# A change to a kernel

A Trainium2 kernel in Tile for eight cores. Each change is traced through the code before it is run; then its result is given, and at the end why.

## The inputs

From the reference program:

~~~python
kernel_name = 'mk_decoder_preln_d1_seqx_r4_683c66'
~~~

The reference program's inputs, by name, type and shape, before any split over the cores:

~~~text
x: bfloat16 [32, 128, 256]
ctx_1024: bfloat16 [32, 128, 256]
L0_attn_Wq: bfloat16 [256, 256]
L0_attn_bq: bfloat16 [256]
L0_attn_Wk: bfloat16 [256, 256]
L0_attn_bk: bfloat16 [256]
L0_attn_Wv: bfloat16 [256, 256]
L0_attn_bv: bfloat16 [256]
L0_attn_Wo: bfloat16 [256, 256]
L0_attn_bo: bfloat16 [256]
L0_xattn_Wq: bfloat16 [256, 256]
L0_xattn_Wk: bfloat16 [256, 256]
L0_xattn_Wv: bfloat16 [256, 256]
L0_ffn_w1_w: bfloat16 [1024, 256]
L0_ffn_w1_s: bfloat16 [1024]
L0_ffn_w2_w: bfloat16 [1024, 256]
L0_ffn_w2_s: bfloat16 [1024]
L0_ffn_h1_w: bfloat16 [1024, 1024]
L0_ffn_h1_s: bfloat16 [1024]
L0_ffn_h2_w: bfloat16 [1024, 1024]
L0_ffn_h2_s: bfloat16 [1024]
L0_ffn_w3_w: bfloat16 [256, 1024]
L0_ffn_w3_s: bfloat16 [256]
~~~

## The kernel

This version passes the check below.

~~~python
from contextlib import ExitStack
from concourse import mybir
F32 = mybir.dt.float32
BF16 = mybir.dt.bfloat16
ACT = mybir.ActivationFunctionType
ALU = mybir.AluOpType
AX = mybir.AxisListType
ENG = mybir.EngineType
GROUPS = [list(range(8))]
EIGHT = ("core_a", "core_b", "hbm")
NB = 4
CARRY = 2
LOW, HIGH = 1e-20, 1e20
def input_shard_spec():
    rows = (EIGHT, None)
    vec = (EIGHT,)
    return {
        "x": (EIGHT, None, None),
        "ctx_1024": (EIGHT, None, None),
        "L0_ffn_w1_w": rows,
        "L0_ffn_w2_w": rows,
        "L0_ffn_h1_w": rows,
        "L0_ffn_h2_w": rows,
        "L0_ffn_w3_w": rows,
        "L0_ffn_w1_s": vec,
        "L0_ffn_w2_s": vec,
        "L0_ffn_h1_s": vec,
        "L0_ffn_h2_s": vec,
        "L0_ffn_w3_s": vec,
    }
ON_DVE = {
    ("aT", 1), ("aT", 3), ("cT", 0), ("cT", 2), ("kT", 3), ("kT1", 3), ("x3T", 2), ("xT2", 0), ("xT2", 1),
    ("xT2", 2), ("xT2", 3),
}
MASKS = ["ddds", "dddp", "ddpp", "dppp"]
X2_POOL = {1}
GATE_POOL = set()
V_BIAS = ["e", "e", "v", "p"]
ODD_ACT = {0}
SPLIT = {0}
SEQUENCE = [
    4, 2, 47, 3, 48, 49, 5, 50, 7, 6, 0, 9, 51, 8, 118, 52, 53, 119, 1, 10, 120, 185, 54, 121, 253, 58, 55, 186, 62,
    254, 187, 122, 59, 188, 56, 63, 40, 60, 123, 57, 41, 13, 124, 61, 111, 64, 189, 14, 65, 255, 125, 67, 112, 80,
    69, 42, 66, 215, 113, 126, 246, 70, 147, 43, 68, 114, 71, 247, 72, 44, 17, 127, 73, 74, 115, 11, 18, 75, 15, 76,
    12, 256, 129, 77, 16, 128, 178, 257, 78, 131, 179, 79, 45, 285, 19, 130, 20, 81, 35, 46, 183, 82, 258, 36, 259,
    132, 83, 190, 37, 264, 84, 191, 38, 85, 21, 137, 265, 86, 196, 39, 22, 192, 266, 184, 87, 133, 135, 23, 88, 251,
    193, 24, 134, 89, 136, 252, 90, 25, 138, 91, 139, 140, 141, 92, 142, 30, 26, 94, 143, 144, 93, 197, 145, 95,
    146, 97, 98, 194, 96, 148, 99, 27, 149, 100, 31, 101, 150, 116, 102, 248, 28, 117, 151, 103, 180, 32, 29, 260,
    152, 104, 153, 105, 181, 106, 195, 33, 261, 107, 154, 198, 249, 199, 182, 155, 108, 202, 156, 109, 204, 157,
    203, 110, 205, 158, 321, 200, 262, 317, 322, 201, 159, 323, 318, 329, 161, 324, 319, 206, 207, 208, 330, 209,
    325, 320, 160, 34, 210, 331, 338, 162, 211, 212, 163, 339, 332, 326, 333, 263, 327, 267, 268, 328, 213, 271,
    334, 275, 214, 340, 272, 250, 273, 216, 269, 164, 274, 335, 217, 336, 270, 218, 219, 165, 166, 220, 167, 337,
    341, 221, 168, 169, 276, 277, 278, 342, 279, 222, 348, 170, 280, 281, 343, 282, 349, 171, 350, 172, 173, 174,
    351, 223, 175, 283, 352, 344, 284, 224, 345, 225, 176, 286, 177, 346, 287, 226, 362, 288, 347, 358, 289, 363,
    290, 291, 366, 364, 359, 370, 365, 367, 360, 227, 371, 361, 353, 229, 372, 354, 373, 368, 379, 355, 374, 369,
    230, 356, 292, 375, 228, 357, 376, 231, 377, 232, 233, 234, 378, 235, 293, 380, 236, 237, 381, 238, 389, 239,
    390, 240, 241, 294, 382, 242, 384, 383, 243, 385, 244, 391, 245, 392, 411, 393, 386, 412, 387, 413, 399, 414,
    388, 295, 400, 403, 296, 401, 407, 404, 402, 297, 405, 408, 420, 298, 409, 406, 415, 410, 416, 421, 300, 422,
    301, 423, 299, 417, 424, 418, 302, 303, 304, 305, 394, 306, 419, 307, 395, 316, 430, 396, 308, 425, 397, 309,
    426, 398, 310, 431, 311, 312, 432, 313, 433, 314, 427, 315, 434, 428, 443, 429, 451, 444, 447, 445, 452, 455,
    453, 448, 435, 449, 456, 446, 436, 457, 459, 458, 450, 464, 454, 460, 437, 461, 438, 462, 439, 465, 463, 466,
    467, 440, 474, 468, 469, 475, 476, 470, 471, 472, 477, 473, 441, 478, 442, 479, 484, 480, 485, 481, 486, 482,
    487, 483, 488,
]
class Bank:
    def __init__(self, kind, dtype=F32):
        self.kind, self.dtype = kind, dtype
        self.rels, self.slot, self.t = 0, None, None
    def __getitem__(self, k):
        return self.t[k]
class Op:
    def __init__(self, eng, cost, fn, deps, acq, rel, table, rows):
        self.eng, self.cost, self.fn, self.deps = eng, cost, fn, deps
        self.acq, self.rel, self.table, self.rows = acq, rel, table, rows
        self.end, self.weight = None, 0.8 if rows else 1.0
class Clock:
    TICK, START = 8192 / 2.4, 8650
    def __init__(self):
        self.columns = [0.0] * 64
    def pace(self, t):
        k = min(int((t + self.START) / self.TICK), 63)
        if self.columns[k - 1] < 3060:
            return 1.625
        return 1.0 if self.columns[k - 2] >= 3060 else 0.8125
    def count(self, t0, t1, columns):
        for k in range(64):
            lo, hi = max(t0, k * self.TICK - self.START), min(t1, (k + 1) * self.TICK - self.START)
            if hi > lo:
                self.columns[k] += columns * (hi - lo) / (t1 - t0)
class Plan:
    KINDS = {"mm": (0, 1, 2, 3), "f": (2, 3, 0, 1), "s": (4, 5, 6, 7)}
    def __init__(self, idle):
        self.ops = []
        self.idle = idle
    def op(self, eng, cost, fn, deps=(), acq=(), rel=(), table=None, rows=False):
        o = Op(eng, cost, fn, [d for d in deps if d is not None], list(acq), list(rel), table, rows)
        for b in o.rel:
            b.rels += 1
        self.ops.append(o)
        return o
    def replay(self):
        free = list(range(8))
        for o in self.ops:
            for b in o.acq:
                b.slot = free.pop(0)
            o.fn()
            for b in o.rel:
                b.rels -= 1
                if b.rels == 0:
                    free.append(b.slot)
    def at(self, t):
        o = Op("X", 0, None, [], [], [], None, False)
        o.end = t
        return o
    def order(self, sequence):
        free = {e: 0.0 for e in ("PE", "ACT", "DVE", "POOL", "WIRE")}
        slot_free = [0.0] * 8
        table, rows = "exp", False
        s_left = sum(1 for o in self.ops if any(b.kind == "s" for b in o.acq))
        out, clock = [], Clock()
        for i in sequence:
            o = self.ops[i]
            t, pick = max(free[o.eng], self.after(o)), []
            for b in o.acq:
                allowed = self.KINDS[b.kind] + (self.KINDS["s"] if b.kind == "f" and s_left == 0 else ())
                pick.append(min((i for i in allowed if i not in pick), key=lambda i: slot_free[i]))
                t = max(t, slot_free[pick[-1]] + 190)
            assert t < float("inf"), "no bank"
            cost = o.cost
            if o.eng == "PE":
                begun = max(free["PE"], 700)
                pace = clock.pace(begun)
                n = int((t - begun - 50) / 107 if pace > 1.5 else (t - begun - 100) * 0.85 / 66)
                unused = [i for i in range(8) if slot_free[i] <= begun]
                if n > 0 and unused:
                    out.append(lambda n=n, i=unused[0]: self.idle(i, n))
                    clock.count(begun, begun + n * 66 * pace, n * 128)
                cost = o.cost * clock.pace(t)
                clock.count(t, t + cost, o.cost * 1.94 * o.weight)
                if o.rows != rows:
                    cost += 108
                rows = o.rows
            if o.table and o.table != table:
                t = max(t, free["ACT"] + 1283)
                table = o.table
            o.end = t + cost
            free[o.eng] = o.end
            for b, i in zip(o.acq, pick):
                b.slot, b.done = i, 0.0
                slot_free[i] = float("inf")
            s_left -= any(b.kind == "s" for b in o.acq)
            for b in o.rel:
                b.rels -= 1
                b.done = max(b.done, o.end)
                if b.rels == 0:
                    slot_free[b.slot] = b.done
            out.append(o.fn)
        return out
    @staticmethod
    def after(o):
        t = 0.0
        for d in o.deps:
            if d.eng != o.eng:
                t = max(t, d.end + (0 if d.eng == "X" else 350 if d.eng == "WIRE" or o.eng == "WIRE" else 190))
            elif o.eng not in ("PE", "WIRE"):
                t = max(t, d.end + 125)
        return t
def kernel(tc, ins, outs):
    nc = tc.nc
    pe, dve, act, pool, sp = nc.tensor, nc.vector, nc.scalar, nc.gpsimd, nc.sync
    out = outs[0]
    zeros = {}
    def idle(slot, n):
        t = pp.tile([128, 512], F32, name="idle", tag=f"p{slot}", bufs=1)
        for _ in range(n):
            pe.matmul(t[:, 0:128], lhsT=zeros["w"][:], rhs=zeros["w"][:], start=True, stop=True)
    plan = Plan(idle)
    into = [plan]
    def op(*a, **k):
        return into[-1].op(*a, **k)
    with ExitStack() as stack:
        cp = stack.enter_context(tc.sbuf_pool(name="const", bufs=1))
        wp = stack.enter_context(tc.sbuf_pool(name="work", bufs=2))
        pp = stack.enter_context(tc.psum_pool(name="ps", bufs=1))
        def single(shape, dtype, name):
            return cp.tile(shape, dtype, name=name)
        def psum(b):
            n = 512 if b.dtype == F32 else 1024
            b.t = pp.tile([128, n], b.dtype, name=f"ps{b.slot}", tag=f"p{b.slot}", bufs=1)
        class Buf:
            def __init__(self, shape, dtype, name, bufs):
                self.args = (shape, dtype, name, bufs)
                self.t = None
            def __getitem__(self, k):
                if self.t is None:
                    shape, dtype, name, bufs = self.args
                    self.t = wp.tile(shape, dtype, name=name, bufs=bufs)
                return self.t[k]
        ident = single([128, 128], BF16, "ident")
        pool.memset(ident[:], 0.0)
        pool.affine_select(out=ident[:], in_=ident[:], compare_op=ALU.not_equal, fill=1.0,
                           base=0, pattern=[[-1, 128]], channel_multiplier=1)
        zeros["w"] = single([128, 128], BF16, "zeros")
        dve.memset(zeros["w"][:], 0.0)
        bias = single([128, 3, 256], BF16, "bias")
        dve.memset(bias[:], 0.0)
        dve.memset(bias[32:64, 0:2, :], 1.0 / 32)
        minus = single([128, 1], F32, "minus")
        dve.memset(minus[:], -1.0)
        ones = single([128, 128], BF16, "ones")
        dve.memset(ones[:], 1.0)
        halfneg = single([128, 1], F32, "halfneg")
        pool.memset(halfneg[:], -0.5)
        warm = single([128, 1], F32, "warm")
        x_bf = single([128, NB, 256], BF16, "x_bf")
        ctx_bf = single([128, NB, 256], BF16, "ctx_bf")
        wnat, nat, came = {}, {}, {}
        def load_w(eng, n, t):
            wnat[n] = single([128, 2, 256], BF16, n)
            eng.dma_start(out=wnat[n][:], in_=ins["L0_" + n].rearrange("(m p) i -> p m i", p=128))
            came[n] = plan.at(t)
        def load_ffn(eng, n, p, when):
            t = single([p, ins["L0_ffn_" + n + "_w"].shape[1]], BF16, n + "n")
            s = single([p, 1], BF16, n + "s")
            eng.dma_start(out=t[:], in_=ins["L0_ffn_" + n + "_w"][:, :])
            eng.dma_start(out=s[:], in_=ins["L0_ffn_" + n + "_s"][:].unsqueeze(1))
            nat[n] = (t, s)
            came[n] = plan.at(when)
        xv = ins["x"].rearrange("b s d -> s b d")
        sp.dma_start(out=x_bf[:, 0, :], in_=xv[:, 0, :])
        load_w(act, "attn_Wq", 2970)
        load_w(sp, "attn_Wk", 3150)
        load_w(act, "attn_Wv", 3700)
        sp.dma_start(out=x_bf[:, 1:, :], in_=xv[:, 1:, :])
        came["x"] = [plan.at(2270)] + [plan.at(4300)] * 3
        bo = single([128, 256], BF16, "bo")
        for i, n in enumerate(("bq", "bk", "bv")):
            (sp, act)[i % 2].dma_start(out=bias[0:1, i, :], in_=ins["L0_attn_" + n][:].unsqueeze(0))
        came["bias"] = plan.at(5000)
        act.activation(out=warm[:], in_=halfneg[:], func=ACT.Exp)
        sp.dma_start(out=ctx_bf[:], in_=ins["ctx_1024"].rearrange("b s d -> s b d"))
        came["ctx"] = plan.at(6500)
        sp.dma_start(out=bo[:], in_=ins["L0_attn_bo"][:].unsqueeze(0).broadcast_to([128, 256]))
        bv = single([128, 256], BF16, "bv")
        sp.dma_start(out=bv[:], in_=ins["L0_attn_bv"][:].unsqueeze(0).broadcast_to([128, 256]))
        came["bo"] = plan.at(7900)
        load_w(sp, "xattn_Wk", 7000)
        load_ffn(sp, "w1", 128, 8000)
        load_ffn(sp, "w2", 128, 8500)
        load_w(sp, "xattn_Wv", 8800)
        load_w(sp, "attn_Wo", 9300)
        load_w(sp, "xattn_Wq", 9800)
        load_ffn(sp, "h1", 128, 10500)
        load_ffn(sp, "h2", 128, 11500)
        load_ffn(sp, "w3", 32, 12500)
        par = single([128, 2], F32, "par")
        band = single([128, 4, 2, 16], F32, "band")
        causal = single([128, 4, 128], BF16, "causal")
        v1 = [single([128, 16, 17], BF16, f"v1_{b}") for b in range(NB)]
        v2 = [single([128, 16, 17], BF16, f"v2_{b}") for b in range(NB)]
        recs = single([128, NB, 16], F32, "recs")
        def mk_band():
            pool.memset(band[:], 0.0)
            pool.affine_select(out=band[:], in_=band[:], compare_op=ALU.not_equal, fill=1.0,
                               base=0, pattern=[[-32, 4], [-16, 2], [-1, 16]], channel_multiplier=1)
        def mk_par():
            dve.tensor_reduce(out=par[:], in_=band[:].rearrange("p j a d -> p a j d"), axis=AX.XY, op=ALU.add)
        def mk_causal():
            pool.memset(causal[:], 1.0)
            pool.affine_select(out=causal[:], in_=causal[:], compare_op=ALU.is_ge, fill=0.0,
                               base=0, pattern=[[0, 4], [1, 128]], channel_multiplier=-1)
        def mk_ones():
            for t in v1 + v2:
                pool.memset(t[:, :, 16:17], 1.0)
            pool.memset(y[CARRY][:, 256:], 0.0)
        c_band = op("POOL", 755, mk_band, [plan.at(302)])
        c_par = op("DVE", 202, mk_par, [c_band])
        c_causal = op("POOL", 1165, mk_causal, [plan.at(302)])
        c_ones = op("POOL", 640, mk_ones, [c_causal])
        wT, wready = {}, {}
        def evac(key, n, dst, src, deps, rel, half=False):
            if key in ON_DVE:
                cost = (n / 1.92 if half else n / 0.96) + 66
                return op("DVE", cost, lambda: dve.tensor_copy(out=dst(), in_=src()), deps, rel=rel)
            return op("ACT", n / 1.2 + 51, lambda: act.copy(out=dst(), in_=src()), deps, rel=rel)
        def flat(t):
            return t.rearrange("p a b -> p (a b)")
        def prep(n, key):
            wT[n] = single([128, 2, 256], BF16, n + "T")
            b = Bank("mm", BF16)
            def mm():
                psum(b)
                for kb in range(2):
                    for mb in range(2):
                        c = kb * 256 + mb * 128
                        pe.transpose(b[:, c : c + 128], wnat[n][:, mb, kb * 128 : kb * 128 + 128], ident[:])
            t = op("PE", 264, mm, [came[n]], acq=[b])
            wready[n] = evac(key, 512, lambda: flat(wT[n][:]), lambda: b[:, 0:512], [t], [b], True)
        fm = single([128, 2, 2, 128], BF16, "w12_mine")
        fa = single([128, 8, 2, 2, 128], BF16, "w12_all")
        h1m = single([128, 8, 128], BF16, "h1_mine")
        h1a = single([128, 8, 8, 128], BF16, "h1_all")
        h2m = single([128, 8, 128], BF16, "h2_mine")
        h2a = single([128, 8, 8, 128], BF16, "h2_all")
        w3m = single([128, 8, 32], BF16, "w3_mine")
        w3a = single([128, 8, 8, 32], BF16, "w3_all")
        wide = [272 if b == CARRY else 256 for b in range(NB)]
        y = [single([128, wide[b]], BF16, f"y{b}") for b in range(NB)]
        every = [single([128, 8, wide[b]], BF16, f"every{b}") for b in range(NB)]
        afresh = [single([128, 8, 256], BF16, f"afresh{b}") for b in range(NB)]
        shared = [
            (fa[:].rearrange("p r a b c -> p r (a b c)"), fm[:].rearrange("p a b c -> p (a b c)")),
            (h1a[:].rearrange("p r a b -> p r (a b)"), flat(h1m[:])),
            (h2a[:].rearrange("p r a b -> p r (a b)"), flat(h2m[:])),
            (w3a[:].rearrange("p r a b -> p r (a b)"), flat(w3m[:])),
        ] + [(every[b][:], y[b][:]) for b in range(NB - 1)]
        shared += [(every[NB - 1][:, :, 128 * i : 128 * i + 128], y[NB - 1][:, 128 * i : 128 * i + 128]) for i in range(2)]
        shared += [(afresh[b][:], y[b][:, 0:256]) for b in range(NB)]
        link, landed = {}, []
        def open_link():
            link["cc"] = stack.enter_context(
                tc.collective(replica_groups=GROUPS, shared_outs=[d for d, _ in shared], sems=len(shared) - 3))
        def send(i):
            cc = link["cc"]
            d, s = shared[i]
            inc = cc.remote_dma_broadcast_einops(d, s, remote_sem=cc.sems[i], repeat="R p f -> S p R f")
            cc.wait_inc(cc.sems[i], inc, acquire=[d])
        c_link = op("POOL", 900, open_link, [plan.at(302)])
        def scaled(n, extra=None):
            t, s = nat[n]
            def f():
                if extra is None:
                    dve.tensor_scalar(out=t[:], in0=t[:], scalar1=s[:], scalar2=None, op0=ALU.mult)
                else:
                    dve.tensor_scalar(out=t[:], in0=t[:], scalar1=s[:], scalar2=extra, op0=ALU.mult, op1=ALU.mult)
            return t, op("DVE", 129 + t.shape[1] * 0.261, f, [came[n]])
        def ffn_weight(i):
            b = Bank("mm", BF16)
            if i == 0:
                srcs = [scaled("w1", 0.5), scaled("w2")]
                def mm():
                    psum(b)
                    for w, (o, _) in enumerate(srcs):
                        for kb in range(2):
                            c = (w * 2 + kb) * 128
                            pe.transpose(b[:, c : c + 128], o[:, kb * 128 : kb * 128 + 128], ident[:])
                cols, dst = 512, shared[0][1]
            else:
                srcs = [scaled(("h1", "h2", "w3")[i - 1])]
                p = 32 if i == 3 else 128
                cols, dst = 8 * p, shared[i][1]
                def mm():
                    psum(b)
                    for kb in range(8):
                        pe.transpose(b[:, kb * p : kb * p + p], srcs[0][0][:, kb * 128 : kb * 128 + 128], ident[0:p, 0:p])
            t = op("PE", (264, 528, 528, 200)[i], mm, [o for _, o in srcs], acq=[b])
            e = evac(("fw", i), cols, lambda: dst, lambda: b[:, 0:cols], [t], [b], True)
            g = op("POOL", 100, lambda: send(i), [e, c_link])
            landed.append(op("WIRE", cols * 5.69, lambda: None, [g]))
        x1 = single([128, NB, 256], F32, "x1")
        x2 = single([128, NB, 256], F32, "x2")
        kT = single([128, NB, 2, 2, 128], BF16, "kT")
        x3T = single([128, NB, 2, 128], BF16, "x3T")
        def heads(t):
            return t.rearrange("p (h d) -> p h d", h=16)
        def layernorm(src, deps, cost=323):
            st = Buf([128, 6], F32, "st", 4)
            mv = Buf([128, 2], F32, "mv", 4)
            ve = Buf([128, 1], F32, "ve", 4)
            rs = Buf([128, 1], F32, "rs", 4)
            xn = Buf([128, 256], BF16, "xn", 4)
            def stats():
                dve.bn_stats(out=st[:], in_=src)
            def aggr():
                dve.bn_aggr(out=mv[:], in_=st[:])
            def eps():
                dve.tensor_scalar(out=ve[:], in0=mv[:, 1:2], scalar1=1e-5, scalar2=None, op0=ALU.add)
            def rstd():
                pool.tensor_tensor(out=rs[:], in0=ve[:], in1=halfneg[:], op=ALU.pow)
            def norm():
                dve.tensor_scalar(out=xn[:], in0=src, scalar1=mv[:, 0:1], scalar2=rs[:],
                                  op0=ALU.subtract, op1=ALU.mult)
            a = op("DVE", 335, stats, deps)
            a = op("DVE", 75, aggr, [a])
            a = op("DVE", 70, eps, [a])
            r = op("POOL", 505, rstd, [a])
            return xn, op("DVE", cost, norm, [r])
        def flip(src, ready, dst, key):
            b = Bank("mm", BF16)
            def mm():
                psum(b)
                for kb in range(2):
                    pe.transpose(b[:, kb * 128 : kb * 128 + 128], src[:, kb * 128 : kb * 128 + 128], ident[:])
            t = op("PE", 130, mm, ready, acq=[b])
            return evac(key, 256, dst, lambda: b[:, 0:256], [t], [b], True)
        def tok_major(ps, xT, w, bi=None):
            for kb in range(2):
                pe.matmul(ps[:, 0:256], lhsT=xT[:, kb, :], rhs=wT[w][:, kb, :],
                          start=(kb == 0), stop=(kb == 1 and bi is None))
            if bi is not None:
                pe.matmul(ps[:, 0:256], lhsT=ones[:], rhs=bias[:, bi, :], start=False, stop=True)
        def chan_major(ps, col, xT, w, bi=None):
            for mb in range(2):
                dst = ps[:, col + mb * 128 : col + mb * 128 + 128]
                for kb in range(2):
                    pe.matmul(dst, lhsT=w(kb, mb), rhs=xT[:, kb, :],
                              start=(kb == 0), stop=(kb == 1 and bi is None))
                if bi is not None:
                    pe.matmul(dst, lhsT=bias[:, bi, mb * 128 : mb * 128 + 128], rhs=ones[:], start=False, stop=True)
        def plain(n):
            return lambda kb, mb: wT[n][:, kb, mb * 128 : mb * 128 + 128]
        def ctx_side(b):
            cT = Buf([128, 2, 128], BF16, "cT", 4)
            f = flip(ctx_bf[:, b, :], [came["ctx"]], lambda: flat(cT[:]), ("cT", b))
            bk, bv = Bank("mm"), Bank("mm")
            def mk():
                psum(bk)
                chan_major(bk, 0, cT, plain("xattn_Wk"))
            def even():
                (dve.tensor_scalar_mul if ("kT", b) in ON_DVE else act.mul)(flat(kT[:, b, 0]), bk[:, 0:256], 0.25)
            def odd():
                if ("kT1", b) in ON_DVE:
                    dve.tensor_scalar(out=flat(kT[:, b, 1]), in0=flat(kT[:, b, 0]), scalar1=par[:, 1:2], scalar2=None, op0=ALU.mult)
                else:
                    pool.tensor_tensor(out=flat(kT[:, b, 1]), in0=flat(kT[:, b, 0]), in1=par[:, 1:2].broadcast_to([128, 256]), op=ALU.mult)
            def mv():
                psum(bv)
                tok_major(bv, cT, "xattn_Wv")
            t = op("PE", 264, mk, [f, wready["xattn_Wk"]], acq=[bk])
            k = [op("DVE", 335, even, [t], rel=[bk]) if ("kT", b) in ON_DVE
                 else op("ACT", 264, even, [t], rel=[bk])]
            k.append(op("DVE", 197, odd, [k[0], c_par]) if ("kT1", b) in ON_DVE
                     else op("POOL", 569, odd, [k[0], c_par]))
            t = op("PE", 264, mv, [f, wready["xattn_Wv"]], acq=[bv])
            v = evac(("v2", b), 256, lambda: v2[b][:, :, 0:16], lambda: heads(bv[:, 0:256]), [t, c_ones], [bv])
            return k, v
        def pv(pts, ready, extra, v):
            o = Bank("mm")
            def mm(j, first):
                def fn():
                    if first:
                        psum(o)
                    for blk in range(2):
                        for pr in range(2):
                            h, c = blk * 8 + j * 2 + pr, (blk * 2 + pr) * 128
                            pe.matmul(o[:, h * 17 : h * 17 + 17], lhsT=pts[j][:, c : c + 128],
                                      rhs=v[:, h, :], start=True, stop=True)
                return fn
            ts = []
            for i, j in enumerate(ready):
                ts.append(op("PE", 86, mm(j, i == 0), [ready[j], extra] + ts[-1:], acq=[o] if i == 0 else ()))
                ts[-1].weight = 0.42
            return o, ts[-1]
        def hv(o):
            return o[:, 0:272].rearrange("p (h e) -> p h e", e=17)
        def attn1(b):
            xn, r = layernorm(x_bf[:, b, :], [came["x"][b]], 256)
            xT = Buf([128, 2, 128], BF16, "xT", 6)
            f = flip(xn, [r], lambda: flat(xT[:]), ("xT1", b))
            sv = Bank("mm")
            e = Buf([128, 4, 128], BF16, "e", 2)
            qk = Buf([128, 4, 128], BF16, "qk", 4)
            qm = Buf([128, 2, 128], BF16, "qm", 4)
            def mv():
                psum(sv)
                tok_major(sv, xT, "attn_Wv", 2 if V_BIAS[b] == "e" else None)
            def vadd(eng, src):
                return lambda: eng.tensor_tensor(out=v1[b][:, :, 0:16], in0=heads(src()), in1=heads(bv[:]), op=ALU.add)
            ph = []
            for blks in [(0,), (1,)] if b in SPLIT else [(0, 1)]:
                n, q = len(blks), Bank("mm")
                part = slice(blks[0], 4, 1 if n == 2 else 2)
                qpart = slice(blks[0], blks[0] + n)
                def mqk(q=q, blks=blks):
                    psum(q)
                    for i, (w, bi) in enumerate((("attn_Wq", 0), ("attn_Wk", 1))):
                        for m, blk in enumerate(blks):
                            c = (i * len(blks) + m) * 128
                            for kb in range(2):
                                pe.matmul(q[:, c : c + 128], lhsT=plain(w)(kb, blk), rhs=xT[:, kb, :], start=(kb == 0), stop=False)
                            pe.matmul(q[:, c : c + 128], lhsT=bias[:, bi, blk * 128 : blk * 128 + 128], rhs=ones[:],
                                      start=False, stop=True)
                def ex(q=q, n=n, part=part):
                    act.activation(out=e[:, part, :], in_=q[:, 0 : n * 256].rearrange("p (a b) -> p a b", b=128),
                                   func=ACT.Exp, bias=minus[:])
                def phi(q=q, n=n, part=part):
                    dve.scalar_tensor_tensor(out=qk[:, part, :], in0=e[:, part, :], scalar=1.0,
                                             in1=q[:, 0 : n * 256].rearrange("p (a b) -> p a b", b=128),
                                             op0=ALU.min, op1=ALU.max)
                def odd(qpart=qpart):
                    if b in ODD_ACT:
                        act.mul(out=qm[:, qpart, :], in_=qk[:, qpart, :], mul=par[:, 1:2])
                    else:
                        dve.tensor_scalar(out=qm[:, qpart, :], in0=qk[:, qpart, :], scalar1=par[:, 1:2],
                                          scalar2=None, op0=ALU.mult)
                t = op("PE", 396 * n, mqk, [f, wready["attn_Wq"], wready["attn_Wk"], came["bias"]], acq=[q])
                x = op("ACT", n * 256 / 1.2 + 144, ex, [t], table="exp")
                u = op("DVE", n * 256 / 0.96 + 68, phi, [x], rel=[q])
                ph.append(op("ACT", n * 107 + 186, odd, [u, c_par]) if b in ODD_ACT
                          else op("DVE", n * 35 + 127, odd, [u, c_par]))
            t = op("PE", 393 if V_BIAS[b] == "e" else 264, mv, [f, wready["attn_Wv"]], acq=[sv])
            if V_BIAS[b] == "e":
                vr = evac(("v1", b), 256, lambda: v1[b][:, :, 0:16], lambda: heads(sv[:, 0:256]), [t, c_ones], [sv])
            elif V_BIAS[b] == "v":
                vr = op("DVE", 335, vadd(dve, lambda: sv[:, 0:256]), [t, c_ones, came["bo"]], rel=[sv])
            else:
                vb = Buf([128, 256], BF16, "vb", 2)
                vr = evac(("v1", b), 256, lambda: vb[:], lambda: sv[:, 0:256], [t], [sv])
                vr = op("POOL", 623, vadd(pool, lambda: vb[:]), [vr, c_ones, came["bo"]])
            sb = [Bank("s") for j in range(4)]
            def ms(blk):
                def fn():
                    for p in range(2):
                        for j in range(4):
                            if blk == 0 and p == 0:
                                psum(sb[j])
                            g = slice(32 * j, 32 * j + (32 if p else 16))
                            c = (blk * 2 + p) * 128
                            pe.matmul(sb[j][:, c : c + 128], lhsT=qk[g, 2 + blk, :],
                                      rhs=qm[g, blk, :] if p else qk[g, blk, :], start=True, stop=True)
                return fn
            t = op("PE", 132, ms(0), [ph[0]], acq=sb, rows=True)
            t = op("PE", 132, ms(1), [t, ph[-1]], rows=True)
            pts = [Buf([128, 4, 128], BF16, "pt", 12) for j in range(4)]
            def on_dve(j):
                return lambda: dve.tensor_tensor(out=flat(pts[j][:]), in0=sb[j][:], in1=flat(causal[:]), op=ALU.mult)
            def on_act(j):
                return lambda: act.copy(out=flat(pts[j][:]), in_=sb[j][:])
            def on_sbuf(j):
                return lambda: dve.tensor_tensor(out=flat(pts[j][:]), in0=flat(pts[j][:]), in1=flat(causal[:]), op=ALU.mult)
            def on_pool(j):
                return lambda: pool.affine_select(out=pts[j][:], in_=pts[j][:], compare_op=ALU.is_ge, fill=0.0,
                                                  base=0, pattern=[[0, 4], [1, 128]], channel_multiplier=-1)
            done = {}
            for how in "pds":
                for j in range(4):
                    if MASKS[b][j] != how:
                        continue
                    if how == "d":
                        done[j] = op("DVE", 602, on_dve(j), [t, c_causal], rel=[sb[j]])
                        continue
                    c = op("ACT", 478, on_act(j), [t], rel=[sb[j]])
                    if how == "p":
                        done[j] = op("POOL", 579, on_pool(j), [c])
                    else:
                        done[j] = op("DVE", 335, on_sbuf(j), [c, c_causal])
            ranks = sorted(range(4), key=lambda j: "dps".index(MASKS[b][j]))
            done = {j: done[j] for j in ranks}
            class Flat:
                def __init__(self, p):
                    self.p = p
                def __getitem__(self, k):
                    return flat(self.p[:])[k]
            o, t = pv([Flat(p) for p in pts], done, vr, v1[b])
            den = Buf([128, 16, 1], F32, "den", 2)
            rec = Buf([128, 16, 1], F32, "rec", 2)
            ao = Buf([128, 256], BF16, "ao", 4)
            def floor():
                dve.tensor_scalar(out=den[:], in0=hv(o)[:, :, 16:17], scalar1=1e-6, scalar2=None, op0=ALU.add)
            def inv():
                dve.reciprocal(out=rec[:], in_=den[:])
            def norm():
                dve.tensor_tensor(out=heads(ao[:]), in0=hv(o)[:, :, 0:16],
                                  in1=rec[:].broadcast_to([128, 16, 16]), op=ALU.mult)
            n = op("DVE", 81, floor, [t])
            n = op("DVE", 169, inv, [n])
            n = op("DVE", 335, norm, [n], rel=[o])
            aT = Buf([128, 2, 128], BF16, "aT", 4)
            f = flip(ao, [n], lambda: flat(aT[:]), ("aT", b))
            w = Bank("mm")
            def mo():
                psum(w)
                tok_major(w, aT, "attn_Wo")
            xr = op("POOL", 623, lambda: pool.tensor_tensor(out=x1[:, b, :], in0=x_bf[:, b, :], in1=bo[:], op=ALU.add),
                    [r, came["bo"]])
            t = op("PE", 264, mo, [f, wready["attn_Wo"]], acq=[w])
            return op("DVE", 335, lambda: dve.tensor_tensor(out=x1[:, b, :], in0=w[:, 0:256], in1=x1[:, b, :], op=ALU.add),
                      [t, xr], rel=[w])
        summed = []
        def plain_scores(b, q, deps):
            ab = [Bank("s") for j in range(4)]
            pts = [Buf([128, 512], BF16, "pt2", 8) for j in range(4)]
            def scores():
                for s in range(4):
                    for j in range(4):
                        if s == 0:
                            psum(ab[j])
                        g = slice(32 * j, 32 * j + (32 if s % 2 else 16))
                        pe.matmul(ab[j][:, s * 128 : s * 128 + 128], lhsT=kT[g, b, s % 2, s // 2, :],
                                  rhs=q[g, s // 2, :], start=True, stop=True)
            def ex(j):
                return lambda: act.activation(out=pts[j][:], in_=ab[j][:], func=ACT.Exp)
            u = op("PE", 264, scores, deps, acq=ab, rows=True)
            return pts, {j: op("ACT", 478, ex(j), [u], rel=[ab[j]], table="exp") for j in range(4)}
        def shifted_scores(esel, negm):
            def f(b, q, deps):
                sb = [Bank("s") for j in range(4)]
                def ml(blk):
                    def fn():
                        for p in range(2):
                            for j in range(4):
                                if blk == 0 and p == 0:
                                    psum(sb[j])
                                g = slice(32 * j, 32 * j + (32 if p else 16))
                                c = (blk * 2 + p) * 128
                                pe.matmul(sb[j][:, c : c + 128], lhsT=q[g, blk, :], rhs=kT[g, b, p, blk, :], start=True, stop=True)
                    return fn
                t = op("PE", 132, ml(0), deps, acq=sb, rows=True)
                t = op("PE", 132, ml(1), [t], rows=True)
                ab = [Bank("s") for j in range(4)]
                pts = [Buf([128, 512], BF16, "pt2", 8) for j in range(4)]
                def cross(js, nm):
                    rows = slice(32 * js[0], 32 * js[-1] + 32)
                    def mx(j):
                        return lambda: dve.tensor_reduce(out=nm[:, j, 0:4], in_=sb[j][:].rearrange("p (s k) -> p s k", s=4),
                                                         axis=AX.X, op=ALU.max, negate=True)
                    tb = Bank("mm", BF16)
                    nmT = Buf([128, 128], BF16, "nmT", 3)
                    def mt():
                        psum(tb)
                        pe.transpose(tb[:, 0:128], flat(nm[:]), ident[:])
                    def scores():
                        for s in range(4):
                            for j in js:
                                if s == 0:
                                    psum(ab[j])
                                g = slice(32 * j, 32 * j + (32 if s % 2 else 16))
                                pe.matmul(ab[j][:, s * 128 : s * 128 + 128], lhsT=kT[g, b, s % 2, s // 2, :],
                                          rhs=q[g, s // 2, :], start=(s == 0), stop=False)
                    def shift():
                        for s in range(4):
                            for j in js:
                                g = slice(32 * j, 32 * j + 32)
                                pe.matmul(ab[j][:, s * 128 : s * 128 + 128], lhsT=esel[g, s, :], rhs=nmT[g, :],
                                          start=False, stop=(s == 3))
                    def ex(j):
                        return lambda: act.activation(out=pts[j][:], in_=ab[j][:], func=ACT.Exp)
                    m = [op("DVE", 598, mx(j), [t], rel=[sb[j]]) for j in js]
                    u = op("PE", 66, mt, m, acq=[tb])
                    nr = evac(("nmT", b), 128, lambda: nmT[rows, :], lambda: tb[rows, 0:128], [u], [tb], True)
                    u = op("PE", 264, scores, m, acq=[ab[j] for j in js], rows=True)
                    u = op("PE", 264, shift, [u, nr], rows=True)
                    return {j: op("ACT", 478, ex(j), [u], rel=[ab[j]], table="exp") for j in js}
                return pts, cross((0, 1, 2, 3), negm)
            return f
        def attn2(b, ready, kr, vr, scores):
            xn, r = layernorm(x1[:, b, :], [ready])
            xT = Buf([128, 2, 128], BF16, "xT", 6)
            f = flip(xn, [r], lambda: flat(xT[:]), ("xT2", b))
            qb = Bank("mm")
            q = Buf([128, 2, 128], BF16, "q2", 4)
            def mq():
                psum(qb)
                chan_major(qb, 0, xT, plain("xattn_Wq"))
            t = op("PE", 264, mq, [f, wready["xattn_Wq"]], acq=[qb])
            qr = evac(("q2", b), 256, lambda: flat(q[:]), lambda: qb[:, 0:256], [t], [qb])
            pts, done = scores(b, q, [qr] + kr)
            o, t = pv(pts, done, vr, v2[b])
            rec = recs[:, b, :].unsqueeze(2)
            ao = Buf([128, 256], F32, "ao2", 2)
            def inv():
                dve.reciprocal(out=rec, in_=hv(o)[:, :, 16:17])
            def norm():
                dve.tensor_tensor(out=heads(ao[:]), in0=hv(o)[:, :, 0:16],
                                  in1=rec.broadcast_to([128, 16, 16]), op=ALU.mult)
            def add():
                eng = pool if b in X2_POOL else dve
                eng.tensor_tensor(out=x2[:, b, :], in0=ao[:], in1=x1[:, b, :], op=ALU.add)
            n = op("DVE", 165, inv, [t])
            summed.append(n)
            n = op("DVE", 335, norm, [n], rel=[o])
            n = (op("POOL", 650, add, [n]) if b in X2_POOL
                 else op("DVE", 335, add, [n]))
            xn, r = layernorm(x2[:, b, :], [n])
            return flip(xn, [r], lambda: flat(x3T[:, b]), ("x3T", b))
        outv = out.rearrange("(r b) s d -> b s r d", r=8)
        hidden = [[single([128, 8, 128], BF16, f"h{n}{b}") for n in "AB"] for b in range(2)]
        def ffn(b, ready, yb, last, sent):
            hA, hB = hidden[b % 2]
            hC = hA
            def silu(m0):
                ps = Bank("f")
                g = Buf([128, 2, 128], F32, "g", 3)
                t = Buf([128, 2, 128], F32, "t", 3)
                def mm():
                    psum(ps)
                    for i in range(2):
                        for w in range(2):
                            c = (w * 2 + i) * 128
                            for kb in range(2):
                                pe.matmul(ps[:, c : c + 128], lhsT=fa[:, m0 + i, w, kb, :], rhs=x3T[:, b, kb, :],
                                          start=(kb == 0), stop=(kb == 1))
                def half():
                    dve.scalar_tensor_tensor(out=flat(t[:]), in0=flat(g[:]), scalar=1.0, in1=ps[:, 0:256],
                                             op0=ALU.add, op1=ALU.mult)
                def gate():
                    dve.tensor_tensor(out=flat(hA[:, m0 : m0 + 2, :]), in0=ps[:, 256:512], in1=flat(t[:]), op=ALU.mult)
                def up():
                    act.copy(out=flat(u[:]), in_=ps[:, 256:512])
                def gate_pool():
                    pool.tensor_tensor(out=flat(hA[:, m0 : m0 + 2, :]), in0=flat(u[:]), in1=flat(t[:]), op=ALU.mult)
                a = op("PE", 528, mm, [ready, landed[0]], acq=[ps])
                h = op("ACT", 264, lambda: act.activation(out=flat(g[:]), in_=ps[:, 0:256], func=ACT.Tanh), [a])
                h = op("DVE", 335, half, [h], rel=[ps])
                if (b, m0) in GATE_POOL:
                    u = Buf([128, 2, 128], F32, "u", 3)
                    c = op("ACT", 264, up, [a], rel=[ps])
                    return op("POOL", 650, gate_pool, [h, c])
                return op("DVE", 335, gate, [h], rel=[ps])
            def layer(wa, src, deps, dst, there):
                done = []
                for m0 in (0, 4):
                    ps = Bank("f")
                    def mm(k0, ps=ps, m0=m0):
                        def fn():
                            if k0 == 0:
                                psum(ps)
                            for i in range(4):
                                for kb in (k0, k0 + 1):
                                    pe.matmul(ps[:, i * 128 : i * 128 + 128], lhsT=wa[:, m0 + i, kb, :], rhs=src[:, kb, :],
                                              start=(kb == 0 and i == 0), stop=(kb == 7 and i == 3))
                        return fn
                    def gelu(ps=ps, m0=m0):
                        act.activation(out=flat(dst[:, m0 : m0 + 4, :]), in_=ps[:], func=ACT.Gelu)
                    t = None
                    for i in range(4):
                        t = op("PE", 528, mm(2 * i), [t, deps[i], there], acq=[ps] if i == 0 else ())
                    done.append(op("ACT", 478, gelu, [t], rel=[ps], table="gelu"))
                return [done[0], done[0], done[1], done[1]]
            d = [silu(m0) for m0 in range(0, 8, 2)]
            d = layer(h1a, hA, d, hB, landed[1])
            d = layer(h2a, hB, d, hC, landed[2])
            for i, (c0, c1) in enumerate(last):
                ps = Bank("f")
                def mm(k0, k1, ps=ps, c0=c0, c1=c1):
                    def fn():
                        if k0 == 0:
                            psum(ps)
                        for kb in range(k0, k1):
                            pe.matmul(ps[:, 0 : c1 - c0], lhsT=hC[:, kb, :], rhs=w3a[:, c0 // 32 : c1 // 32, kb, :],
                                      start=(kb == 0), stop=(kb == 7))
                    return fn
                def add(ps=ps, c0=c0, c1=c1):
                    dve.tensor_tensor(out=yb[:, c0:c1], in0=ps[:, 0 : c1 - c0], in1=x2[:, b, c0:c1], op=ALU.add)
                n = c1 - c0
                t = op("PE", n * 2.06, mm(0, 4), [d[0], landed[3]], acq=[ps])
                t = op("PE", n * 2.06, mm(4, 8), [t, d[2]])
                sent(i, n, op("DVE", 66 + n / 0.96, add, [t], rel=[ps]))
        unsafe = {}
        def check():
            low = wp.tile([128, NB, 16], F32, name="low", bufs=1)
            both = wp.tile([128, NB, 16], F32, name="both", bufs=1)
            dve.tensor_scalar(out=flat(low[:]), in0=flat(recs[:]), scalar1=LOW, scalar2=None, op0=ALU.is_ge)
            dve.scalar_tensor_tensor(out=flat(both[:]), in0=flat(recs[:]), scalar=HIGH, in1=flat(low[:]),
                                     op0=ALU.is_le, op1=ALU.mult)
            dve.tensor_reduce(out=y[CARRY][:, 256:257], in_=flat(both[:]), axis=AX.X, op=ALU.min)
        def verdict(arrived):
            ok = Buf([128, 1], BF16, "ok", 1)
            ps = Bank("f")
            safe = single([1, 1], mybir.dt.int32, "safe")
            def least():
                dve.tensor_reduce(out=ok[:], in_=every[CARRY][:, :, 256], axis=AX.X, op=ALU.min)
            def total():
                psum(ps)
                pe.matmul(ps[0:1, 0:1], lhsT=ok[:], rhs=ones[:, 0:1], start=True, stop=True)
            def keep():
                dve.tensor_copy(out=safe[:], in_=ps[0:1, 0:1])
            t = op("DVE", 75, least, [arrived])
            t = op("PE", 66, total, [t], acq=[ps])
            op("DVE", 66, keep, [t], rel=[ps])
            unsafe["tokens"] = safe
        prep("attn_Wq", "Wq")
        prep("attn_Wk", "Wk")
        prep("attn_Wv", "Wv")
        prep("attn_Wo", "Wo")
        prep("xattn_Wk", "xWk")
        prep("xattn_Wv", "xWv")
        prep("xattn_Wq", "xWq")
        for i in range(4):
            ffn_weight(i)
        x3 = []
        for b in range(NB):
            kr, vr = ctx_side(b)
            x3.append(attn2(b, attn1(b), kr, vr, plain_scores))
        checked = op("DVE", 350, check, summed[:])
        def leave(b):
            before = []
            def sent(i, n, t):
                def give():
                    send(4 + b + i)
                    if b < NB - 1 or i == 1:
                        sp.dma_start(out=outv[b], in_=every[b][:, :, 0:256])
                g = op("POOL", 100, give, [t] + before[-1:] + ([checked] if b == CARRY else []))
                before.append(g)
                w = op("WIRE", n * 5.69, lambda: None, [g])
                w
                if b == CARRY:
                    verdict(w)
            return sent
        for b in range(NB):
            ffn(b, x3[b], y[b], [(0, 128), (128, 256)] if b == NB - 1 else [(0, 256)], leave(b))
        with tc.manual_schedule(engines={ENG.PE, ENG.Activation, ENG.DVE, ENG.Pool}):
            for issue in plan.order(SEQUENCE):
                issue()
        safe = nc.values_load(unsafe["tokens"][:], min_val=0, max_val=128)
        with tc.If(safe < 128):
            esel = single([128, 4, 128], BF16, "esel")
            negm = single([128, 4, 32], BF16, "negm")
            pool.memset(esel[:], 0.0)
            for j in range(4):
                pool.affine_select(out=esel[:], in_=esel[:], compare_op=ALU.not_equal, fill=1.0,
                                   base=-32 * j, pattern=[[-1, 4], [0, 128]], channel_multiplier=1)
            pool.memset(negm[:], 0.0)
            again = Plan(idle)
            into.append(again)
            for b in range(NB):
                r = attn2(b, None, [], None, shifted_scores(esel, negm))
                ffn(b, r, y[b], [(0, 256)], lambda i, n, t: None)
            again.replay()
            cc = link["cc"]
            inc = sum(cc.remote_dma_broadcast_einops(d, t, remote_sem=cc.sems[-1], repeat="R p f -> S p R f")
                      for d, t in shared[-NB:])
            cc.wait_inc(cc.sems[-1], inc, acquire=[t[:] for t in afresh])
            for b in range(NB):
                sp.dma_start(out=outv[b], in_=afresh[b][:])
~~~

## The check

Each version is built for the chip and then run in the instruction-level simulator with its race detector on. The run must end, and the outputs must be finite and agree with the reference within bounds. A version can fail by a data race, a semaphore race, a deadlock, NaN or inf, wrong values, a read of memory that it has not written, or a refusal by the build. The simulator fills memory that was never written with NaN and refuses most reads of bytes that still belong to an earlier tile. Tile gives a tile its slot at its first write; tiles of one tag take their slots in the order in which the code first writes them, while other ready work may be reordered; a deadlock over slots is found when the kernel is built. The race detector takes semaphore waits and drains, with what follows from them, as order. Queue order serves between TensorE's matmuls and transposes, except in the row-tile case below; on another engine it does not order a compute instruction's write after an earlier compute instruction's read, whatever the distance. It also counts as data races, when nothing orders them, two engines on one PSUM bank and 32-partition quadrant, reads included; two matmuls from different row tiles of one tiling mode into one bank and quadrant; and two Pool instructions in which different Q7 cores both read or both write the same 16 partitions, the cores being counted from each operand's start partition. A wait on an engine's compute instruction covers its earlier compute instructions. Most reads of SBUF or PSUM bytes last written under another tensor's name are refused, padding included.

## Change 1, to the kernel above

~~~diff
--- before.py
+++ after.py
@@ -29,38 +29,38 @@
         "L0_ffn_w3_s": vec,
     }
 ON_DVE = {
-    ("aT", 1), ("aT", 3), ("cT", 0), ("cT", 2), ("kT", 3), ("kT1", 3), ("x3T", 2), ("xT2", 0), ("xT2", 1),
-    ("xT2", 2), ("xT2", 3),
+    ("aT", 0), ("aT", 1), ("aT", 3), ("fw", 3), ("kT", 1), ("kT1", 1), ("kT1", 2), ("q2", 3), ("v2", 0), ("v2", 2),
+    ("v2", 3), ("x3T", 3), ("xT1", 3), ("xT2", 0), ("xT2", 1),
 }
-MASKS = ["ddds", "dddp", "ddpp", "dppp"]
+MASKS = ["ddps", "dppp", "dppp", "dppp"]
 X2_POOL = {1}
-GATE_POOL = set()
-V_BIAS = ["e", "e", "v", "p"]
-ODD_ACT = {0}
+GATE_POOL = {(0, 0), (0, 2), (1, 0), (1, 2)}
+V_BIAS = ["e", "e", "e", "p"]
+ODD_ACT = {2}
 SPLIT = {0}
 SEQUENCE = [
-    4, 2, 47, 3, 48, 49, 5, 50, 7, 6, 0, 9, 51, 8, 118, 52, 53, 119, 1, 10, 120, 185, 54, 121, 253, 58, 55, 186, 62,
-    254, 187, 122, 59, 188, 56, 63, 40, 60, 123, 57, 41, 13, 124, 61, 111, 64, 189, 14, 65, 255, 125, 67, 112, 80,
-    69, 42, 66, 215, 113, 126, 246, 70, 147, 43, 68, 114, 71, 247, 72, 44, 17, 127, 73, 74, 115, 11, 18, 75, 15, 76,
-    12, 256, 129, 77, 16, 128, 178, 257, 78, 131, 179, 79, 45, 285, 19, 130, 20, 81, 35, 46, 183, 82, 258, 36, 259,
-    132, 83, 190, 37, 264, 84, 191, 38, 85, 21, 137, 265, 86, 196, 39, 22, 192, 266, 184, 87, 133, 135, 23, 88, 251,
-    193, 24, 134, 89, 136, 252, 90, 25, 138, 91, 139, 140, 141, 92, 142, 30, 26, 94, 143, 144, 93, 197, 145, 95,
-    146, 97, 98, 194, 96, 148, 99, 27, 149, 100, 31, 101, 150, 116, 102, 248, 28, 117, 151, 103, 180, 32, 29, 260,
-    152, 104, 153, 105, 181, 106, 195, 33, 261, 107, 154, 198, 249, 199, 182, 155, 108, 202, 156, 109, 204, 157,
-    203, 110, 205, 158, 321, 200, 262, 317, 322, 201, 159, 323, 318, 329, 161, 324, 319, 206, 207, 208, 330, 209,
-    325, 320, 160, 34, 210, 331, 338, 162, 211, 212, 163, 339, 332, 326, 333, 263, 327, 267, 268, 328, 213, 271,
-    334, 275, 214, 340, 272, 250, 273, 216, 269, 164, 274, 335, 217, 336, 270, 218, 219, 165, 166, 220, 167, 337,
-    341, 221, 168, 169, 276, 277, 278, 342, 279, 222, 348, 170, 280, 281, 343, 282, 349, 171, 350, 172, 173, 174,
-    351, 223, 175, 283, 352, 344, 284, 224, 345, 225, 176, 286, 177, 346, 287, 226, 362, 288, 347, 358, 289, 363,
-    290, 291, 366, 364, 359, 370, 365, 367, 360, 227, 371, 361, 353, 229, 372, 354, 373, 368, 379, 355, 374, 369,
-    230, 356, 292, 375, 228, 357, 376, 231, 377, 232, 233, 234, 378, 235, 293, 380, 236, 237, 381, 238, 389, 239,
-    390, 240, 241, 294, 382, 242, 384, 383, 243, 385, 244, 391, 245, 392, 411, 393, 386, 412, 387, 413, 399, 414,
-    388, 295, 400, 403, 296, 401, 407, 404, 402, 297, 405, 408, 420, 298, 409, 406, 415, 410, 416, 421, 300, 422,
-    301, 423, 299, 417, 424, 418, 302, 303, 304, 305, 394, 306, 419, 307, 395, 316, 430, 396, 308, 425, 397, 309,
-    426, 398, 310, 431, 311, 312, 432, 313, 433, 314, 427, 315, 434, 428, 443, 429, 451, 444, 447, 445, 452, 455,
-    453, 448, 435, 449, 456, 446, 436, 457, 459, 458, 450, 464, 454, 460, 437, 461, 438, 462, 439, 465, 463, 466,
-    467, 440, 474, 468, 469, 475, 476, 470, 471, 472, 477, 473, 441, 478, 442, 479, 484, 480, 485, 481, 486, 482,
-    487, 483, 488,
+    2, 3, 0, 47, 48, 49, 5, 1, 50, 7, 6, 4, 9, 51, 8, 119, 52, 53, 120, 121, 10, 188, 54, 122, 189, 58, 190, 55, 62,
+    123, 191, 59, 56, 124, 63, 60, 125, 112, 250, 57, 113, 61, 40, 192, 64, 41, 65, 257, 181, 66, 193, 69, 81, 126,
+    70, 68, 219, 127, 71, 67, 182, 258, 259, 251, 128, 11, 260, 194, 72, 73, 74, 12, 75, 150, 129, 199, 76, 261,
+    132, 20, 200, 133, 289, 19, 195, 77, 138, 30, 134, 78, 139, 13, 140, 196, 262, 79, 135, 80, 14, 197, 82, 136,
+    114, 83, 17, 198, 115, 137, 130, 18, 84, 201, 263, 131, 202, 85, 42, 86, 35, 205, 141, 87, 142, 143, 25, 144,
+    43, 36, 206, 203, 145, 88, 26, 146, 207, 44, 147, 89, 27, 90, 208, 148, 37, 91, 149, 38, 21, 209, 204, 92, 151,
+    39, 22, 15, 28, 152, 93, 16, 23, 153, 210, 211, 96, 212, 213, 154, 45, 155, 24, 214, 117, 95, 156, 215, 255, 46,
+    118, 116, 94, 31, 157, 256, 97, 158, 32, 159, 98, 99, 100, 216, 101, 160, 102, 217, 103, 161, 252, 33, 29, 218,
+    104, 162, 253, 220, 105, 164, 254, 186, 106, 221, 183, 163, 268, 107, 222, 184, 108, 167, 269, 168, 223, 264,
+    165, 224, 185, 225, 109, 166, 187, 169, 270, 110, 226, 111, 170, 265, 171, 227, 321, 172, 228, 266, 326, 173,
+    322, 324, 335, 267, 327, 323, 329, 229, 328, 336, 271, 34, 325, 230, 272, 331, 337, 273, 330, 279, 339, 275,
+    338, 274, 277, 280, 340, 174, 332, 175, 281, 278, 231, 176, 333, 344, 276, 234, 334, 345, 235, 177, 233, 282,
+    283, 341, 284, 232, 285, 342, 286, 178, 236, 237, 238, 343, 287, 239, 346, 288, 240, 179, 241, 347, 180, 242,
+    290, 348, 354, 243, 291, 364, 244, 245, 292, 369, 246, 365, 293, 367, 374, 294, 372, 247, 295, 370, 355, 366,
+    375, 356, 368, 376, 371, 357, 296, 373, 349, 377, 358, 350, 351, 352, 382, 353, 383, 359, 360, 387, 361, 378,
+    362, 384, 363, 379, 297, 380, 388, 298, 381, 389, 385, 248, 299, 386, 390, 300, 249, 392, 391, 407, 415, 408,
+    397, 409, 416, 301, 417, 393, 410, 304, 418, 428, 411, 302, 419, 305, 394, 303, 395, 412, 420, 398, 396, 421,
+    413, 399, 414, 400, 422, 429, 401, 423, 306, 424, 307, 308, 309, 402, 310, 311, 403, 320, 425, 404, 312, 426,
+    405, 313, 430, 406, 427, 314, 431, 315, 316, 433, 432, 317, 434, 435, 436, 318, 438, 437, 319, 439, 463, 459,
+    464, 451, 465, 460, 455, 461, 452, 440, 453, 456, 441, 457, 454, 443, 442, 466, 467, 462, 458, 444, 468, 445,
+    472, 446, 469, 447, 470, 473, 471, 474, 448, 475, 482, 476, 483, 484, 477, 478, 479, 480, 485, 481, 449, 486,
+    450, 487, 492, 488, 493, 489, 494, 490, 495, 491, 496,
 ]
 class Bank:
     def __init__(self, kind, dtype=F32):
~~~

### Trace

1. The diff by hunk.
 - `ON_DVE`: moves evacuations between ACT and DVE (`cT` 0 and 2 and others to ACT; `kT` 1, `q2` 3, `v2` 0, 2, 3, `fw` 3 and others to DVE). Same buffers and banks.
 - `MASKS`: b0 `ddps`, b1 to b3 `dppp`. Touches `pt` (12 slots), the `s` banks and `causal`.
 - `GATE_POOL`: (0,0), (0,2), (1,0), (1,2). Adds ACT `up`, Pool `gate_pool` and tag `u` (3 slots).
 - `V_BIAS`: b2 goes from `v` to `e`. `ODD_ACT`: from {0} to {2}.
 - `SEQUENCE`: new issue order, ending at index 496 instead of 488.

2. Does the op count match? Masks `p` and `s` cost two ops and `d` one. The old extras were 1+1+2+3 = 7; the new are 2+3+3+3 = 11, so +4. `GATE_POOL` adds one `up` per entry, +4. `V_BIAS` `v` and `e` both cost one. The total is 489 + 8 = 497, indices 0 to 496, which agrees with the list.

3. Numbering, needed for the order:
 - Constants 0-4; `prep` 5-18; ffn weights 19-39.
 - b0 is 40-111, b1 112-180, b2 181-249, b3 250-319; `checked` is 320.
 - ffn(0) is 321-363, with silu groups 321-325, 326-330, 331-334, 335-338.
 - ffn(1) is 364-406. ffn(2) is 407-447, then `verdict` 448-450.
 - ffn(3) is 451-496. Its silu groups (matmul, tanh, half, gate) are 451-454 (m0=0), 455-458 (m0=2), 459-462 (m0=4) and 463-466 (m0=6).

4. Does the order respect `deps`? A dependency issued late would leave `d.end` as None.
 - First trips: 2, 3, 0, then 1 after 0; 54 after 53, 6, 8; 72-75 after 68, 69, 67, 71.
 - Middle: 325 comes after 323 and 324, and 339 after 325 and 29; 373 after 371 and 372; 394 after 391.
 - Last: 446 after 445 and 320; 495 after 490 and 494.
 All precede their users, and 450 follows 449. Closed by the list.

5. The new gate: `up` reads `ps[:, 256:512]` on ACT while `half` reads `ps[:, 0:256]` on DVE. Is that a bank conflict? The Trainium skill's PSUM page makes read against read on one bank and quadrant a collision for two engines. Both are accesses of one tile, and Tile serialises a same-bank pair of engines within a tensor. `gate_pool` reads only `u` and `t`, both in SBUF, so Pool stays off PSUM. Both `half` and `up` name `rel=[ps]`, so `b.rels` is 2 and the bank is freed after both. Closed.

6. `V_BIAS` `e` for b2: `tok_major(..., 2)` adds `ones` times `bias[:, 2, :]`. Rows 1 to 127 are zero by `dve.memset(bias[:], 0.0)`, because the 1/32 rows cover `0:2` only; row 0 holds bv. The added value is bv. Correct.

7. `ODD_ACT` b2 is not split, so `qpart` is 0:2 and `act.mul` writes both halves of `qm` from `qk[:, 0:2, :]` with the scalar `par[:, 1:2]`, written by op 1. Correct values, legal operand.

8. Masks: `on_act` copies the whole bank to `pts[j]`, and `on_pool` selects in place, full 128 partitions. For b0, j=3 uses `on_sbuf` with `causal`, written by op 2 at the front. `pv` order follows `ranks`, and 141-144 name 140, 135, 137, 139, all issued earlier. Closed.

9. `order` tracks PSUM slots only, through `slot_free`. SBUF `Buf` tiles get a slot at first access, so each rotating tag must be checked against the new order.
 - `pt`: the 13th tile (273) comes after b0's reads 72-75. Within 12.
 - `pt2`: the 9th tile (234) comes after 98-101. Within 8.
 - `xn`, `mv`, `xT`, `e`, `den`, `ao2`: each reused tile has its earlier reader issued first, for example 196 (third `e`) after 56 and 60.
 - `u`: two each in ffn(0) and ffn(1), 324 and 329 read by 325 and 330, before 367. Within 3.
 - `g`: ffn(0) 322, 327, 336, 332 with halves 323 and 328 issued before 336. ffn(3): 464, 465, 460, 461, 452, 453, 456, at most one or two live. Within 3.

10. `t` is `Buf([128, 2, 128], F32, "t", 3)`, first written by `half` and last read by `gate`. Can four be live?
 - ffn(0): 323, 328, 325 (read), 337, 330 (read), 338 (read), 333, 334. At most two live.
 - ffn(1): 366, 368 (read), 376, 371, 373 (read), 377 (read), 380, 381. At most two.
 - ffn(2): 409, 417, 410 (read), 418 (read), 421, 413, 414, 422. At most two.
 - ffn(3): the list reads `464, 451, 465, 460, 455, 461, 452, 440, 453, 456, 441, 457, 454, 443, 442, 466, 467, 462, 458`. Halves 465, 461, 453 fill all three slots; 457 is the fourth first write. The gates that would free a slot are 454, 466 and 462, and all come after 457.

11. Is the numbering in step 10 sure? 463 and 459 are issued right after 319, the last `x3T` evacuation, as the PE matmuls they should be; 467, the first h1 matmul, needs gate 454 and comes after it. The old list, eight lower, has halves 445, 453, 449, then gate 446, then half 457: three live, with one freed before the fourth. The new list puts the fourth half before any gate.

12. Can the gates move ahead? `half` and `gate` for b=3 are both `dve` instructions, since (3, m0) is not in `GATE_POOL`. They are issued inside `tc.manual_schedule(engines={... ENG.DVE ...})`, which fixes DVE to the issue order. The write of 457 waits for the release of a `t` slot; that release waits for 454, 466 or 462; each stands behind 457 on the same engine. This is a cycle over slots, found when the kernel is built.

13. Remaining places: the sends come in order 3, 1, 0, 2, each with its own `cc.sems[i]`, the same on every core; op 4 (`open_link`) precedes 38, the first send. No semaphore is shared anew.

14. Weighing: values, engines, banks and dependencies of the new options hold up. The fault met first, and on every schedule of the printed order, is the fourth live `t` tile in ffn(3) against three slots, with its releasers behind it on DVE. The forecast is a deadlock at build. The remaining doubt is whether the manual schedule lets a ready gate pass a blocked half.

Verdict before the run: it deadlocks (chance of passing: 7 in 100).

### Result

The version deadlocked.

~~~text
concourse.bass_interp.DeadlockException: Deadlock detected!
Tile t_1883 (needed by I-1884, InstTensorScalarPtr from kernel.py::694) is waiting for a slot of tag 't' (without tag= or offset=, a tile's tag is its name) of pool 'work' (bufs=3); all of that tag's slots are held by t_1846, t_1859, t_1871.
If the tiles on a line above must be live at the same time, raise bufs= for their tag or give some of them another tag.
Core 0, ins I-1885, InstTensorTensor from kernel.py::697 deadlocked waiting for instruction I-1884, InstTensorScalarPtr from kernel.py::694 to start in instruction I-1885
Core 0, ins I-1892, InstTensorTensor from kernel.py::697 deadlocked waiting for instruction I-1885, InstTensorTensor from kernel.py::697 to start in instruction I-1892
Core 0, ins I-1894, InstMatmult from kernel.py::720 deadlocked waiting for instruction I-1885, InstTensorTensor from kernel.py::697 to complete in instruction I-1894
Core 0, ins I-1895, InstMatmult from kernel.py::720 deadlocked waiting for instruction I-1885, InstTensorTensor from kernel.py::697 to complete in instruction I-1895
Core 0, ins I-1895, InstMatmult from kernel.py::720 deadlocked waiting for instruction I-1894, InstMatmult from kernel.py::720 to start in instruction I-1895
Core 0, ins I-1896, InstMatmult from kernel.py::720 deadlocked waiting for instruction I-1895, InstMatmult from kernel.py::720 to start in instruction I-1896
Core 0, ins I-1897, InstMatmult from kernel.py::720 deadlocked waiting fo
~~~

## Trying a fix

Steps 10 to 12 found this: `t_1883`, I-1884 is half 457; `t_1846`, `t_1859`, `t_1871` are the halves 465, 461, 453; I-1885 is gate 454, queued behind it. Issuing 454 before 457 frees a slot without more SBUF; no other printed half has this slip.

~~~diff
--- before.py
+++ after.py
@@ -59,5 +59,5 @@
     413, 399, 414, 400, 422, 429, 401, 423, 306, 424, 307, 308, 309, 402, 310, 311, 403, 320, 425, 404, 312, 426,
     405, 313, 430, 406, 427, 314, 431, 315, 316, 433, 432, 317, 434, 435, 436, 318, 438, 437, 319, 439, 463, 459,
-    464, 451, 465, 460, 455, 461, 452, 440, 453, 456, 441, 457, 454, 443, 442, 466, 467, 462, 458, 444, 468, 445,
+    464, 451, 465, 460, 455, 461, 452, 440, 453, 456, 441, 454, 457, 443, 442, 466, 467, 462, 458, 444, 468, 445,
     472, 446, 469, 447, 470, 473, 471, 474, 448, 475, 482, 476, 483, 484, 477, 478, 479, 480, 485, 481, 449, 486,
     450, 487, 492, 488, 493, 489, 494, 490, 495, 491, 496,
~~~

Gate 454 needs only half 453, already issued, and is the last reader of that `t` tile, so 457 finds a slot. At most three tiles of `t` are then live. The swap keeps every dependency and both releases of each `f` bank; later gates need no slot of `t`. The risk left is a race in the new options, such as `up` beside `half`, which the build failure hid; Tile should order those. Chance of passing: 88 in 100.

The patched version passed the check.

The run confirms that the order of 454 and 457 alone made the deadlock, and that the change's new options pass with it; the patched version was not run on a chip. The patch cures the fault. It gives up the chance for half 457 to go ahead of gate 454 on DVE and keeps the rest of the change. The message names another place to mend: `bufs` of tag `t`.

## Why change 1 failed

A tile's slot is free only after its last access, here its last reader. Under `manual_schedule` a DVE op cannot pass a blocked one ahead of it, so where the releasing gates are DVE ops too, as all four of ffn(3) are, at least one of them must be issued before the half that needs the slot. `order` models only PSUM slots and cannot catch a breach; the old list kept to the rule by its printed order alone.

The rule is from the code and the message. The build stops while the instructions are being ordered, so no program exists and nothing reaches a chip.

The trace in hindsight. Steps 10 to 12 decided it, and the old-list comparison in step 11 recounts correctly too. Two slips do not touch the verdict: step 1 says that `ON_DVE` moves evacuations between ACT and DVE, but its `kT1` keys move an op between Pool and DVE; and in step 11 op 439 stands between 319 and 463. Step 12 took from the name `manual_schedule` that DVE keeps the issue order; the message settles that, and with it the doubt left in step 14. Step 9 checked several tags by one example only. Steps 5 to 8 cleared the new `GATE_POOL`, `V_BIAS`, `ODD_ACT` and `MASKS` settings, and the patched version passes with them unchanged.

To carry over. When a hand-fixed issue order changes, recount for each rotating SBUF tag how many tiles are first written before an earlier one's last reader is issued. If the count exceeds `bufs` and every reader that would release a slot must wait for the write that needs it, by its place later on the same manually ordered engine or through other instructions that wait for that write, the build deadlocks.
